# A change to a kernel

A Trainium2 kernel in raw Bass. Each change is traced through the code before it is run; then its result is given, and at the end why.

## The inputs

The reference program's inputs, by name, type and shape:

~~~text
L0_attn_x: float32 [8, 512, 256]
L0_attn_Wq: float32 [256, 256]
L0_attn_Wk: float32 [256, 256]
L0_attn_Wv: float32 [256, 256]
L0_attn_Wb: float32 [256, 4]
L0_attn_conv_q: float32 [256, 1, 4]
L0_attn_conv_k: float32 [256, 1, 4]
L0_attn_conv_v: float32 [256, 1, 4]
L0_attn_g: float32 [64]
L0_attn_Wo: float32 [256, 256]
L0_ffn_centroids: float32 [8, 256]
L0_ffn_ln_g: float32 [8, 256]
L0_ffn_ln_b: float32 [8, 256]
L0_ffn_w1: float32 [8, 256, 1024]
L0_ffn_b1: float32 [8, 1024]
L0_ffn_w2: float32 [8, 1024, 256]
L0_ffn_b2: float32 [8, 256]
~~~

## The kernel

This version passes the check below. Parts that the changes do not touch are left out, as marked.

~~~python
import concourse.bass as bass
from concourse import mybir
from contextlib import ExitStack
P = 128
D = 256
B, L = 8, 512
T = B * L
NT = T // P
TB = L // P
NH, HD = 4, 64
C = 64
NC = L // C
KS = 4
# ... lines 14 to 16 left out
EPS = 1e-5
LEVELS = [2, 4, 8, 16, 32]
NL = len(LEVELS)
CORR = B
# ... lines 21 to 27 left out
for _n, _w in (("ident", P), ("ones", P), ("head_ones", P),
               ("head_cols", 2), ("neg_upper", P), ("first_merge", P),
               ("merge", NL * P), ("minus_2i", P), ("tril_rows", B * CORR), ("earlier", P),
# ... lines 31 to 37 left out
for _n, _w in (("taps", 6 * KS), ("ln_g", E * 2), ("ln_b", E * 2), ("b1", E * FC), ("g", 1), ("cw", 2 * (E + NH))):
# ... lines 39 to 41 left out
def block_kernel(nc, x, con, ids, prm, wqkv, wo, w1, w2, b2, out):
# ... lines 43 to 45 left out
    with ctx:
        def sb(name, shape, dt=fp32):
            return ctx.enter_context(nc.sbuf_tensor(name, shape, dt))
        def sem(name):
            return ctx.enter_context(nc.semaphore(name))
# ... lines 51 to 56 left out
        def w1_of(slot, k, h):
            return W[:, bass.ds(slot * WE + (k * F + h * 512), 512)]
        def w2_of(slot, c):
            return W[:, bass.ds(slot * WE + (2 * F + c * D), D)]
# ... lines 61 to 67 left out
        def con_(name, lo=0, n=None):
            a, w = CON[name]
            return CO[:, a + lo:a + lo + (w if n is None else n)]
        def prm_(name, lo=0, n=None):
            a, w = PRM[name]
# ... lines 73 to 78 stand in the diff
        RS = sb("RS", [P, 4, NT])
        AB = sb("AB", [P, NT, E + NH])
        MX = sb("MX", [P, NT])
        ALPHA = sb("ALPHA", [P, NT])
        BETA = sb("BETA", [P, NT, NH])
# ... lines 84 to 87 left out
        XT = sb("XT", [P, 2, L])
        QKV = sb("QKV", [P, 6, L])
        KK = sb("KK", [P, TB, 3 * D])
        KTT = sb("KTT", [P, 4, L])
        RAW = [sb(f"RAW{i}", [P, KS - 1 + L]) for i in range(2)]
        SQ = sb("SQ", [P, 2, L])
# ... lines 94 to 100 stand in the diff
        KWU = sb("KWU", [P, 4, NC])
        KEEP = sb("KEEP", [P, 2, NC])
        SD = sb("SD", [P, 2, NC + 1])
# ... lines 104 to 116 stand in the diff
        HT = sb("HT", [P, FC, P])
        YO = sb("YO", [P, D])
        CUR = [sb(f"CUR{i}", [P, 1], i32) for i in range(2)]
        YT = [H[:, :, :].rearrange("p a b -> p (a b)").rearrange("p (t d) -> p t d", d=D),
              HT[:, :, :].rearrange("p a b -> p (a b)").rearrange("p (t d) -> p t d", d=D)]
        RT = [v[:, a, o:o + 256] for v in (Y2, YS) for a in range(2) for o in (0, 256)]
        RB = SQ[:, :, :].rearrange("p a b -> p (a b)")
        RSM = sb("RSM", [P, 3, E])
        SCR = sb("SCR", [P, 2, NT])
        PS = [ctx.enter_context(nc.psum_tensor(f"PS{i}", [P, 512], fp32)) for i in range(8)]
# ... lines 127 to 138 left out
        s_xt_stored = [sem(f"xt_stored{i}") for i in range(2)]
# ... lines 140 to 168 left out
        s_gates_ready = sem("gates_ready")
# ... lines 170 to 172 left out
        s_h_ps = sem("h_ps")
        s_xgt_ready = sem("xgt_ready")
        s_ht_ps = sem("ht_ps")
        s_y_ps = sem("y_ps")
        s_ht_dve = sem("ht_dve")
# ... lines 178 to 184 stand in the diff
        s_wu_done = sem("wu_done")
        s_t1_done = sem("t1_done")
        s_t1_read = sem("t1_read")
        s_kwu_ready = sem("kwu_ready")
        s_a_done = sem("a_done")
        s_a_masked = sem("a_masked")
        s_lt_ready = sem("lt_ready")
        s_xt_init = sem("xt_init")
        s_q8_k = sem("q8_k")
        s_q8_r = sem("q8_r")
        s_q8_kr = sem("q8_kr")
        s_lv1_done = sem("lv1_done")
# ... lines 197 to 203 stand in the diff
        s_pp_ready = sem("pp_ready")
        s_wu_read = sem("wu_read")
        s_keep_ready = sem("keep_ready")
        s_scan_ready = sem("scan_ready")
# ... lines 208 to 213 stand in the diff
        s_yn_r = sem("yn_r")
        s_o_ready = sem("o_ready")
        s_proj_done = sem("proj_done")
        s_ksq_ready = sem("ksq_ready")
        s_rstd_ln = sem("rstd_ln")
        s_aff_done = sem("aff_done")
# ... lines 220 to 228 stand in the diff
        s_x_init = sem("x_init")
        s_xy_ready = sem("xy_ready")
        s_lv2_done = sem("lv2_done")
        s_yn_done = sem("yn_done")
        s_yn_ln = sem("yn_ln")
        block = ctx.enter_context(nc.Block())
        rows = "(t p) d -> p t d"
        def chunks(ap, k=NC):
            return ap.rearrange("p h (n c) -> p h n c", n=k)
        def cols(v, half, s):
            return v.rearrange("p (n c) -> p n c", c=2 * s)[:, :, half * s:half * s + s]
        def is_block(j):
            return not isinstance(j, int) or 0 <= j < NBLK
        def parts_of(b):
            first, last = (isinstance(b, int) and b == n for n in (0, B - 1))
            js = [SETS * b + (FIRST_SETS - 1 - SETS + r) for r in range(SETS)]
            if first:
# ... lines 246 to 249 left out
            lo, hi = (FIRST_SLOT if first else 0), (SUM_SLOT - 3 if last else SLOTS)
# ... lines 251 to 258 left out
        def _(sp):
            sp.dma_start(CO[:, :], con).then_inc(s_ld_con, 16)
            for g in range(B):
                sp.dma_start(XX[:, g * TB:(g + 1) * TB, :],
                             x[g * L:(g + 1) * L, :].rearrange(rows, p=P)).then_inc(s_ld_x[g], 16)
# ... lines 264 to 274 left out
            def store_norms(i, h):
                sp.wait_ge(s_xn2_ready, 2 * i + h + 1)
                sp.sem_inc(s_wait_carrier, 1)
                sp.dma_start(ffn_rows[bass.ds((2 * i + h) * L, L), :].rearrange(rows, p=P),
# ... lines 279 to 281 left out
                for k in range(2):
                    sp.dma_start(xn_cols[k, :, bass.ds((2 * i + h) * L, L)], XTA[h][:, k, :]
                                 ).then_inc(s_xt_stored[h], 16)
# ... lines 285 to 313 left out
            def fetch(g):
                if g >= 2:
                    sp.wait_ge(s_out_stored[g % 2], 16 * (g // 2))
                sp.dma_start(YT[g % 2], expert_rows[g * L:(g + 1) * L, :].rearrange(rows, p=P)
# ... lines 318 to 320 left out
            for g in range(B):
                sp.wait_ge(s_summed, g + 1)
                sp.dma_start(out[g * L:(g + 1) * L, :].rearrange(rows, p=P), YT[g % 2]
# ... lines 324 to 329 left out
        def _(pool):
            for i in range(2):
                last = pool.memset(RAW[i][:, 0:KS - 1], 0.0)
# ... lines 333 to 335 left out
            def residual(i, h):
# ... lines 337 to 340 left out
                v = XX[:, bass.ds((2 * i + h) * TB, TB), :]
# ... lines 342 to 347 left out
            for t in range(NT):
                pool.indirect_dma_start(out=slot_token,
                                        out_offset=bass.IndirectOffsetOnAxis(ap=SLOT[:, t:t + 1], axis=0),
                                        in_=IDS[:, t:t + 1], in_offset=None).then_inc(s_slot_scattered, 16)
            def rows_of(j):
                pool.wait_ge(s_rows_in, 16 * j)
                pool.sem_inc(s_wait_carrier, 1)
                pool.tensor_copy(CUR[0][:, :], IDX[:, bass.ds(j, 1)]).then_inc(s_idx_cur[0], 1)
# ... lines 356 to 359 left out
                pool.indirect_dma_start(out=XG[:, :], out_offset=None, in_=ffn_rows,
                                        in_offset=bass.IndirectOffsetOnAxis(ap=CUR[0][:, 0:1], axis=0),
                                        bounds_check=T - 1, oob_is_err=False).then_inc(s_rows_in, 16)
            def put(j):
                pool.wait_ge(s_y_out, 16 * j)
                pool.sem_inc(s_wait_carrier, 1)
                pool.tensor_copy(CUR[1][:, :], IDX[:, bass.ds(j, 1)]).then_inc(s_idx_cur[1], 1)
# ... lines 367 to 370 left out
                pool.indirect_dma_start(out=expert_rows,
                                        out_offset=bass.IndirectOffsetOnAxis(ap=CUR[1][:, 0:1], axis=0),
# ... lines 373 to 390 left out
        def _(dve):
# ... lines 392 to 396 left out
            def tile_of(g, t):
                return XX[:, bass.ds(g * TB + t, 1), :].rearrange("p a d -> p (a d)")
# ... lines 399 to 408 left out
            def normalise(i, h):
# ... lines 410 to 412 left out
                for n in range(2):
                    ins = dve.scalar_tensor_tensor(RS[:, 2 + n, bass.ds(g * TB, TB)],
                                                   MV[h][:, :, 0], -1.0,
                                                   RS[:, n, bass.ds(g * TB, TB)], ALU.mult, ALU.mult)
                ins.then_inc(s_shift, 1)
                dve.wait_ge(s_shift, g + 1)
                if not (isinstance(i, int) and i == 0):
                    dve.wait_ge(s_xn_t, g - 1)
                    dve.wait_ge(s_xx_ready, g - 1)
                for t in range(TB):
                    ins = dve.tensor_scalar(XN[h][:, t, :], tile_of(g, t), RS[:, 0, bass.ds(g * TB + t, 1)],
                                            RS[:, 2, bass.ds(g * TB + t, 1)], ALU.mult, ALU.add)
# ... lines 425 to 446 left out
            rank8 = con_("rank8").unsqueeze(1).to_broadcast([P, NT, E])
            chain(dve.tensor_tensor(te[1], te[0], rank8, ALU.mult))
# ... lines 449 to 453 left out
            dve.reciprocal(ALPHA[:, :], ALPHA[:, :]).then_inc(s_gates_ready, 1)
            chain(dve.tensor_scalar(BETA[:, :, :], BETA[:, :, :], 1.0, None, ALU.add))
            dve.reciprocal(BETA[:, :, :], BETA[:, :, :]).then_inc(s_gates_ready, 1)
            dve.wait_ge(s_counts, 1)
            chain(dve.tensor_copy(et[3], PS[7][:, 0:256].rearrange("p (t e) -> p e t", e=E)))
            chain(dve.tensor_tensor_scan(RT[4], con_("not_first"), RT[3], 0.0, ALU.mult, ALU.add))
            total = et[4][:, :, NT - 1:NT]
            chain(dve.tensor_tensor(et[5], total.to_broadcast([P, E, NT]),
                                    con_("thresholds").rearrange("p (e k) -> p e k", e=E), ALU.is_gt))
            chain(dve.tensor_reduce(RSM[:, 0, :], et[5], AX, ALU.add))
            chain(dve.tensor_tensor_scan(RSM[:, 1, :], ones[:, 0:E], RSM[:, 0, :], 0.0, ALU.mult, ALU.add))
            chain(dve.tensor_tensor(RSM[:, 2, :], RSM[:, 1, :], RSM[:, 0, :], ALU.subtract))
            chain(dve.tensor_scalar(RSM[:, 2, :], RSM[:, 2, :], float(P), None, ALU.mult))
# ... lines 467 to 470 left out
            chain(dve.tensor_tensor(te[7], te[6], te[2], ALU.mult))
# ... lines 472 to 476 left out
            chain(dve.tensor_tensor(jb, con_("block_ids").rearrange("p (j e) -> p j e", e=E),
# ... lines 478 to 481 left out
            chain(dve.tensor_scalar(e3, eb, float(RING), float(-RING), ALU.is_ge, ALU.mult))
            chain(dve.tensor_scalar(e6, eb, float(2 * RING), float(-RING), ALU.is_ge, ALU.mult))
# ... lines 484 to 487 left out
            for k in range(2):
                dve.tensor_scalar(WOG[:, k, :], WOG[:, k, :], prm_("g"), None, ALU.mult).then_inc(s_wog_ready, 1)
            dve.sem_inc(s_finished, 1)
            def combine(g):
                dve.wait_ge(s_yt_in[g % 2], 16 * (g // 2) + 16)
                dve.wait_ge(s_base_ready, 2 * g + 2)
                for t in range(TB):
                    n = g * TB + t
                    ins = dve.scalar_tensor_tensor(YT[g % 2][:, t, :], YT[g % 2][:, t, :], ALPHA[:, n:n + 1],
                                                   XX[:, n, :], ALU.mult, ALU.add)
                ins.then_inc(s_summed, 1)
            def expert(j):
                return dve.value_load(EB[0:1, 0, bass.ds(j, 1)], min_val=0, max_val=E - 1)
            def rows_in(j):
# ... lines 502 to 504 left out
                for k in range(2):
                    ins = dve.tensor_scalar(XGT[:, k, :], PS[6][:, k * P:(k + 1) * P],
                                            PR[:, bass.ds(e * 2 + (PRM["ln_g"][0] + k), 1)],
                                            PR[:, bass.ds(e * 2 + (PRM["ln_b"][0] + k), 1)], ALU.mult, ALU.add)
                ins.then_inc(s_xgt_ready, 1)
            def relu(j):
# ... lines 511 to 513 left out
                for c in range(4, FC):
                    ins = dve.tensor_scalar(HT[:, c, :], PS[6][:, (c - 4) * P:(c - 3) * P],
                                            PR[:, bass.ds(e * FC + (PRM["b1"][0] + c), 1)], 0.0, ALU.add, ALU.max)
                ins.then_inc(s_ht_dve, 1)
            def finish(j):
# ... lines 519 to 521 left out
                dve.tensor_tensor(YO[:, :], PS[7][:, 0:D], B2[:, bass.ds(e, 1), :].rearrange("p a d -> p (a d)"),
                                  ALU.add).then_inc(s_finished, 1)
            def part(todo):
                for j, n in next(todo):
                    if n == 0 and is_block(j + 1):
                        rows_in(j + 1)
                    elif n == 1 and is_block(j - 1):
                        finish(j - 1)
                    elif n == 4 and is_block(j):
                        relu(j)
                    elif n == 6:
                        combine(j)
            def tap(f, m, j):
                if j == 0:
# ... lines 536 to 560 stand in the diff
                if first:
                    dve.wait_ge(s_xx_ready, B)
                    for h in range(2):
                        dve.wait_ge(s_xn2_stored[h], 16 * (B // 2))
                for p in range(2):
                    for t in (2 * p, 2 * p + 1):
                        dve.wait_ge(s_t1_done, 4 * b + t + 1)
                        ps = PS[(1, 3)[t % 2]]
                        kk = KK[:, t, 0:2 * D].rearrange("p (a h d) -> p a h d", a=2, h=NH)
                        for a in range(2):
                            dve.tensor_tensor(kk[:, a], ps[:, 0:D].rearrange("p (h d) -> p h d", h=NH),
                                              CF[:, t, a, :].unsqueeze(2).to_broadcast([P, NH, HD]), ALU.mult)
                        dve.tensor_tensor(KK[:, t, 2 * D:3 * D].rearrange("p (h d) -> p h d", h=NH),
                                          ps[:, D:2 * D].rearrange("p (h d) -> p h d", h=NH),
                                          BETA[:, bass.ds(b * TB + t, 1), :].rearrange("p a h -> p (a h)")
                                          .unsqueeze(2).to_broadcast([P, NH, HD]), ALU.mult
                                          ).then_inc(s_t1_read, 1)
                    for _ in range(4):
# ... lines 579 to 585 stand in the diff
                dve.wait_ge(s_a_masked, b + 1)
                dve.tensor_tensor(lt, lt, ident.unsqueeze(1).to_broadcast([P, TB, P]), ALU.add
                                  ).then_inc(s_lt_ready, 1)
                dve.wait_ge(s_lt_ready, b + 1)
                dve.tensor_tensor(XY[:, 1, :].rearrange("p (t c) -> p t c", c=P), lt,
                                  con_("first_merge").unsqueeze(1).to_broadcast([P, TB, P]), ALU.mult
                                  ).then_inc(s_xt_init, 1)
                for h in range(2):
                    ins = dve.tensor_tensor(Q8[1][:, h], q8[h], k8[h], ALU.mult)
                ins.then_inc(s_q8_k, 1)
                dve.wait_ge(s_q8_r, b + 1)
                dve.wait_ge(s_q8_k, b + 1)
                dve.tensor_tensor(Q8[1][:, :, :, :], Q8[1][:, :, :, :], Q8[2][:, :, :, :], ALU.mult
# ... lines 599 to 601 left out
                for l, s in enumerate(LEVELS):
                    dve.wait_ge(s_lv1_done, NL * b + l + 1)
                    dve.tensor_tensor(WV[:, :].rearrange("p (t c) -> p t c", c=P),
                                      PS[2][:, :].rearrange("p (t c) -> p t c", c=P),
                                      con_("merge", l * P, P).unsqueeze(1).to_broadcast([P, TB, P]), ALU.mult
                                      ).then_inc(s_lv1_read, 1)
                    part(todo)
                    if l == 1:
                        dve.wait_ge(s_a8_done, b + 1)
                        dve.tensor_tensor(A8[:, :, :], PS[3][:, 0:64].rearrange("p (n c) -> p n c", c=CORR),
                                          con_("tril_rows").rearrange("p (b c) -> p b c", b=B)
                                          [:, bass.ds(b, 1), :].to_broadcast([P, NC, CORR]), ALU.mult
                                          ).then_inc(s_a8_masked, 1)
                        dve.wait_ge(s_a8_masked, b + 1)
                        dve.wait_ge(s_q8_n, b + 1)
# ... lines 617 to 625 stand in the diff
                                         XY[:, 1, :].rearrange("p (t c) -> p t c", c=P), 3.0,
# ... lines 627 to 632 stand in the diff
                    if t or not first:
                        dve.wait_ge(s_kwu_ready, 4 * b + t - 1)
                    pp = PP[:, t % 2]
                    for a in range(2):
                        ins = dve.tensor_tensor(pp[:, 2 * a:2 * a + 2, :],
                                                ps[:, a * D:(a + 1) * D].rearrange("p (h c) -> p h c", h=2),
                                                KTT[:, 0:2, t * P:(t + 1) * P], ALU.mult)
                    ins.then_inc(s_pp_ready, 1)
                    dve.tensor_copy(WU8[:, :, 2 * t:2 * t + 2, :],
                                    ps.rearrange("p (c n k) -> p c n k", c=4, n=2)[:, :, :, 0:CORR]
# ... lines 643 to 648 left out
                dve.tensor_scalar(KEEP[:, :, :], KWU[:, 0:2, :], -1.0, 1.0, ALU.mult, ALU.add
                                  ).then_inc(s_keep_ready, 1)
                dve.wait_ge(s_keep_ready, b + 1)
                if first:
                    dve.wait_ge(s_sd_zero, 1)
                for h in range(2):
                    ins = dve.tensor_tensor_scan(SD[:, h, 1:NC + 1], KEEP[:, h, :], KWU[:, 2 + h, :], 0.0,
                                                 ALU.mult, ALU.add)
# ... lines 657 to 659 left out
                for h in range(2):
                    ins = dve.tensor_tensor(chunks(Y2[:, :, :])[:, h], chunks(QKV[:, 4:6, :])[:, h],
                                            SD[:, h, 0:NC].unsqueeze(2).to_broadcast([P, NC, C]), ALU.mult)
                ins.then_inc(s_y_ready, 1)
                sd8 = SD[:, :, 0:NC].unsqueeze(3).to_broadcast([P, 2, NC, CORR])
                dve.wait_ge(s_wu_read, 4 * b + 4)
                dve.tensor_tensor(Q8[5][:, :, :, :], WU8[:, 0:2], sd8, ALU.mult).then_inc(s_u8_b, 1)
                dve.wait_ge(s_u8_b, 3 * b + 1)
                dve.tensor_tensor(Q8[5][:, :, :, :], WU8[:, 2:4], Q8[5][:, :, :, :], ALU.subtract
                                  ).then_inc(s_u8_b, 1)
                dve.wait_ge(s_u8_b, 3 * b + 2)
                dve.wait_ge(s_u8_a, b + 1)
                dve.tensor_tensor(Q8[5][:, :, :, :], Q8[5][:, :, :, :], Q8[4][:, :, :, :], ALU.mult
# ... lines 673 to 675 left out
                y8 = chunks(Y2[:, :, :])
                for h in range(2):
                    ins = dve.tensor_tensor(y8[:, h, :, 0:CORR], y8[:, h, :, 0:CORR], Q8[5][:, h], ALU.add)
                ins.then_inc(s_y_fixed, 1)
                part(todo)
                part(todo)
                dve.wait_ge(s_ysq_ready, b + 1)
# ... lines 683 to 698 stand in the diff
                    dve.wait_ge(s_wo_done, 2 * b + u + 1)
                    v = XX[:, bass.ds(b * TB + 2 * u, 2), :]
                    dve.tensor_tensor(v, PS[(1, 3)[u]][:, :].rearrange("p (t d) -> p t d", t=2), v, ALU.add
                                      ).then_inc(s_base_ready, 1)
            dve.wait_ge(s_pads_zeroed, 1)
# ... lines 704 to 709 stand in the diff
            with dve.Fori(1, B - 2) as b:
                back(b, True)
            back(B - 2, True)
            back(B - 1, False)
            combine(B - 1)
        @block.scalar
        def _(act):
            log_exp = "natural_log_exp_and_others"
            act.preload_act_table_set(log_exp)
            act.wait_ge(s_ld_con, 16)
            def load_xt(f):
                if not (isinstance(f, int) and f == 0):
                    act.wait_ge(s_proj_done, 6 * f)
                for k in range(2):
                    act.dma_start(XT[:, k, :], xn_cols[k, :, bass.ds(f * L, L)]).then_inc(s_xt_in, 16)
            def project(f, m):
                n = 6 * f + m
                act.wait_ge(s_proj_done, n + 1)
                if not (isinstance(f, int) and f == 0 and m < 2):
                    act.wait_ge(s_conv, (KS - 1) * (n - 1))
# ... lines 730 to 740 stand in the diff
                act.sem_inc(s_wait_carrier, 1)
                var = MV[h][:, :, 1]
                act.activation(RS[:, 0, bass.ds(g * TB, TB)], var, ACT.Ln, bias=eps)
                act.activation(RS[:, 1, bass.ds(g * TB, TB)], var, ACT.Ln, scale=1.0 + EPS, bias=eps_sq
                               ).then_inc(s_rstd_ln, 1)
                act.wait_ge(s_rstd_ln, g + 1)
                act.sem_inc(s_wait_carrier, 1)
                act.activation(RS[:, 0:2, bass.ds(g * TB, TB)], RS[:, 0:2, bass.ds(g * TB, TB)], ACT.Exp,
                               scale=-0.5).then_inc(s_rstd, 1)
            def norms(i, h):
                late = not (isinstance(i, int) and i == 0)
# ... lines 752 to 756 left out
                for t in range(TB):
                    ins = act.activation(XN2[h][:, t, :], XX[:, bass.ds(g * TB + t, 1), :]
                                         .rearrange("p a d -> p (a d)"), ACT.Identity,
                                         scale=RS[:, 1, bass.ds(g * TB + t, 1)],
                                         bias=RS[:, 3, bass.ds(g * TB + t, 1)])
                ins.then_inc(s_xn2_ready, 1)
                act.wait_ge(s_xn_t, g + 1)
                if late:
                    act.wait_ge(s_aff_done, g - 1)
                    act.wait_ge(s_xt_stored[h], 32 * i)
                for k in range(2):
                    ins = act.activation(XTA[h][:, k, :], PS[2 * h + k][:, :], ACT.Copy)
# ... lines 769 to 771 left out
            def affinities(g, h):
                act.wait_ge(s_aff_done, g + 1)
                act.activation(AB[:, bass.ds(g * TB, TB), :],
                               PS[4 + h][:, 0:TB * (E + NH)].rearrange("p (t n) -> p t n", t=TB), ACT.Copy
# ... lines 776 to 786 left out
            act.wait_ge(s_xt_stored[0], 32)
# ... lines 788 to 793 left out
            project(0, 0)
            act.wait_ge(s_route_a, 1)
            act.wait_ge(s_ab_ready, B)
            act.activation(ALPHA[:, :], MX[:, :], ACT.Exp, scale=-1.0).then_inc(s_gate_exp, 1)
            act.activation(BETA[:, :, :], AB[:, :, E:E + NH], ACT.Exp, scale=-1.0).then_inc(s_gate_exp, 1)
            def hidden(j, h):
                act.wait_ge(s_h_ps, 2 * j + h + 1)
                if not (isinstance(j, int) and j == 0):
                    act.wait_ge(s_ht_ps, 2 * j + h - 1)
                act.activation(H[:, h, :], PS[4 + h][:, :], ACT.Copy).then_inc(s_h_act, 1)
            def relu(j):
                e = act.value_load(EB[0:1, 0, bass.ds(j, 1)], min_val=0, max_val=E - 1)
                act.wait_ge(s_ht_ps, 2 * j + 1)
                act.wait_ge(s_y_ps, j)
                for c in range(4):
                    ins = act.activation(HT[:, c, :], PS[6][:, c * P:(c + 1) * P], ACT.Relu,
                                         bias=PR[:, bass.ds(e * FC + (PRM["b1"][0] + c), 1)])
                ins.then_inc(s_ht_act, 1)
            def part(todo):
                for j, n in next(todo):
                    if n == 2 and is_block(j):
                        relu(j)
                    elif n == 3 and is_block(j + 1):
                        hidden(j + 1, 0)
                    elif n == 5 and is_block(j + 1):
                        hidden(j + 1, 1)
            def silu_kv(f):
                act.wait_ge(s_conv, (KS - 1) * (6 * f + 4))
# ... lines 822 to 853 stand in the diff
                    part(todo)
                    part(todo)
                    for t in (2 * p, 2 * p + 1):
                        act.wait_ge(s_t2_done, 4 * b + t + 1)
                        act.activation(KTT[:, :, t * P:(t + 1) * P],
                                       PS[(1, 3)[t % 2]][:, :].rearrange("p (c t) -> p c t", c=4), ACT.Copy
                                       ).then_inc(s_t2_read, 1)
                    part(todo)
                    part(todo)
                part(todo)
# ... lines 864 to 869 stand in the diff
                    act.wait_ge(s_lv2_done, NL * b + l + 1)
                    nb = L // (2 * s)
                    if l < NL - 1:
                        out_ = bass.AP(XY, 0, [[2 * L, P], [L + s, 2], [2 * s, nb], [1, s]])
                        act.activation(out_, PS[2][:, :].rearrange("p (x n c) -> p x n c", x=2, c=s), ACT.Copy
                                       ).then_inc(s_lv2_read, 1)
                    else:
# ... lines 877 to 884 stand in the diff
                if more:
                    silu_kv(f)
                for _ in range(TB - 1):
                    part(todo)
                act.wait_ge(s_y_fixed, b + 1)
# ... lines 890 to 896 stand in the diff
                for h in range(2):
                    act.wait_ge(s_yn_done, 2 * b + h + 1)
                    act.activation(YS[:, h, :], PS[2 + h][:, :], ACT.Ln).then_inc(s_yn_ln, 1)
# ... lines 900 to 924 stand in the diff
                back(b, True)
            back(B - 2, True)
            back(B - 1, False)
        @block.tensor
        def _(pe):
            pe.wait_ge(s_ld_con, 16)
            pe.wait_ge(s_ld_prm, 16)
            def columns(i, h):
                g = 2 * i + h
                pe.wait_ge(s_xn_ready, g + 1)
                if not (isinstance(i, int) and i == 0):
# ... lines 936 to 941 left out
            def affinities(i, h):
                g = 2 * i + h
                n = E + NH
                pe.wait_ge(s_xt_ready, g + 1)
                if not (isinstance(i, int) and i == 0):
                    pe.wait_ge(s_ab_ready, g - 1)
                for t in range(TB):
                    for k in range(2):
                        ins = pe.matmul(PS[4 + h][:, t * n:(t + 1) * n], XTA[h][:, k, t * P:(t + 1) * P],
# ... lines 951 to 961 left out
            def rows_t(j):
                pe.wait_ge(s_rows_in, 16 * j + 16)
                if not (isinstance(j, int) and j == 0):
# ... lines 965 to 968 left out
            def slot_of(j):
                return pe.value_load(EB[0:1, 1, bass.ds(j, 1)], min_val=0, max_val=RING - 1)
            def up(j, h):
                slot = slot_of(j)
                if h == 0:
                    e = pe.value_load(EB[0:1, 0, bass.ds(j, 1)], min_val=0, max_val=E - 1)
                    pe.wait_ge(s_w_ready, e + 1)
                    pe.wait_ge(s_xgt_ready, j + 1)
                if not (isinstance(j, int) and j == 0):
# ... lines 978 to 1001 left out
            def part(todo):
                for j, n in next(todo):
                    if n == 0:
                        if is_block(j + 1):
                            rows_t(j + 1)
                        if is_block(j - 1):
                            down(j - 1, 0)
                    elif n == 1 and is_block(j - 1):
                        down(j - 1, 1)
                    elif n in (2, 4) and is_block(j):
                        turn(j, (n - 2) // 2)
                    elif n in (3, 5) and is_block(j + 1):
                        up(j + 1, (n - 3) // 2)
# ... lines 1015 to 1045 stand in the diff
                            pe.wait_ge(s_t2_read, 4 * b + t - 1)
                        for c in range(4):
                            ins = pe.transpose(PS[(1, 3)[t % 2]][:, c * P:(c + 1) * P],
                                               QKV[:, c, t * P:(t + 1) * P], ident)
                        ins.then_inc(s_t1_done, 1)
                    part(todo)
                    part(todo)
                    for t in (2 * p, 2 * p + 1):
                        pe.wait_ge(s_t1_read, 4 * b + t + 1)
# ... lines 1055 to 1061 left out
                for t in range(TB):
                    sl = slice(t * P, (t + 1) * P)
                    for h in range(2):
                        ins = pe.matmul(PS[1][:, sl], KTT[:, h, sl], KTT[:, 2 + h, sl], start=(h == 0), stop=(h == 1))
                ins.then_inc(s_a_done, 1)
                part(todo)
                part(todo)
                pe.wait_ge(s_xt_init, b + 1)
                for t in range(TB):
# ... lines 1071 to 1081 stand in the diff
                        sl = slice(t * P, (t + 1) * P)
                        ins = pe.matmul(PS[2][:, sl], LT[:, sl], XY[:, 0, sl], start=True, stop=True)
                    ins.then_inc(s_lv1_done, 1)
                    if l == 0:
                        pe.wait_ge(s_q8_kr, b + 1)
                        for h in range(2):
# ... lines 1088 to 1095 stand in the diff
                    for x in range(2) if l < NL - 1 else (1,):
                        for t in range(TB):
                            o = PS[2][:, (x * TB + t) * 64:(x * TB + t + 1) * 64]
                            wv = WV[:, t * P:(t + 1) * P]
                            if x == 0:
                                ins = pe.matmul(o.rearrange("p (n c) -> p n c", n=nb), XY[:, 1, t * P:(t + 1) * P],
                                                cols(wv, 0, s), start=True, stop=True)
                            else:
# ... lines 1104 to 1111 stand in the diff
                for t in range(TB):
                    if t == 0:
                        pe.wait_ge(s_a8_masked, b + 1)
                    elif t > 1:
                        pe.wait_ge(s_wu_read, 4 * b + t - 1)
                    for c in range(4):
                        ins = pe.matmul(PS[(3, 1)[t % 2]][:, c * P:(c + 1) * P],
                                        KK[:, t, (2 + c) * P:(3 + c) * P], WV[:, t * P:(t + 1) * P],
# ... lines 1120 to 1128 stand in the diff
                pe.wait_ge(s_wu_read, 4 * b + 4)
# ... lines 1130 to 1139 stand in the diff
                    for t in (2 * u, 2 * u + 1):
                        for h in range(2):
                            ins = pe.matmul(PS[(1, 3)[u]][:, (t % 2) * D:(t % 2 + 1) * D],
                                            Y2[:, h, t * P:(t + 1) * P], WOG[:, h, :],
                                            start=(h == 0), stop=(h == 1))
# ... lines 1145 to 1149 left out
            for k in range(2):
                project(0, 0, k)
            pe.wait_ge(s_route_a, 2)
            pe.wait_ge(s_ab_ready, B)
            pe.matmul(PS[6][:, 0:256], con_("earlier"), RT[2], start=True, stop=True)
            pe.matmul(PS[7][:, 0:256], ones, RT[2], start=True, stop=True).then_inc(s_counts, 1)
            for m in range(1, 6):
                for k in range(2):
# ... lines 1158 to 1163 stand in the diff
            back(B - 2, True)
            back(B - 1, False)
def constants():
    import numpy as np
    p = np.arange(P)[:, None]
# ... lines 1169 to 1171 left out
    parts = {
        "ident": np.eye(P), "ones": np.ones((P, P)), "head_ones": same_head,
        "head_cols": (p // HD == np.arange(2)[None, :]),
        "neg_upper": -lower.T,
        "minus_2i": -2.0 * np.eye(P),
        "tril_rows": np.tile((np.arange(CORR)[None, :] <= np.arange(B)[:, None]).reshape(1, -1), (P, 1)),
# ... lines 1178 to 1182 left out
        "eps": np.full((P, 1), EPS), "eps_sq": np.full((P, 1), EPS * EPS),
# ... lines 1184 to 1193 left out
def kernel(L0_attn_x, L0_attn_Wq, L0_attn_Wk, L0_attn_Wv, L0_attn_Wb, L0_attn_conv_q, L0_attn_conv_k,
# ... lines 1195 to 1202 left out
    taps = np.concatenate([np.asarray(w).reshape(2, P, KS).transpose(1, 0, 2).reshape(P, 2 * KS)
                           for w in (L0_attn_conv_k, L0_attn_conv_v, L0_attn_conv_q)], 1)
    cw = np.concatenate([np.asarray(L0_ffn_centroids).T, np.asarray(L0_attn_Wb)], 1)
    prm = np.concatenate([taps, by_part(L0_ffn_ln_g, 2), by_part(L0_ffn_ln_b, 2), by_part(L0_ffn_b1, FC),
                          np.tile(np.asarray(L0_attn_g), 2).reshape(P, 1),
                          cw.reshape(2, P, E + NH).transpose(1, 0, 2).reshape(P, -1)], 1)
# ... lines 1209 to 1219 left out
    return r.results[0]["out"].reshape(B, L, D)
~~~

## The check

Each version is built for the chip and then run in the instruction-level simulator with its race detector on. The run must end, and the outputs must be finite and agree with the reference within bounds. A version can fail by a data race, a semaphore race, a deadlock, NaN or inf, wrong values, a read of memory that it has not written, or a refusal by the build. The simulator fills memory that was never written with NaN and refuses most reads of bytes that still belong to an earlier tile.

## Change 1, to the kernel above

~~~diff
--- before.py
+++ after.py
@@ -73,6 +73,8 @@
             return PR[:, a + lo:a + lo + (w if n is None else n)]
         ident, ones, eps = con_("ident"), con_("ones"), con_("eps")
         eps_sq = con_("eps_sq")
+        def conv_of(m):
+            return QKV[:, m, :] if m < 4 else QC[:, m - 4, :]
         CW = prm_("cw").rearrange("p (k n) -> p k n", k=2)
         ST = [sb(f"ST{h}", [P, TB, 6]) for h in range(2)]
         MV = [sb(f"MV{h}", [P, TB, 2]) for h in range(2)]
@@ -94,7 +96,8 @@
         YS = sb("YS", [P, 2, L])
         RK = sb("RK", [P, TB, NH])
         CF = sb("CF", [P, TB, 2, NH])
-        LL = sb("LL", [P, 2, L])
+        LT = sb("LT", [P, L])
+        QC = sb("QC", [P, 2, L])
         XY = sb("XY", [P, 2, L])
         WV = sb("WV", [P, L])
         WU8 = sb("WU8", [P, 4, NC, CORR])
@@ -104,13 +107,12 @@
         Y2 = sb("Y2", [P, 2, L])
         Q8 = [sb(f"Q8_{i}", [P, 2, NC, CORR]) for i in range(6)]
         A8 = sb("A8", [P, NC, CORR])
-        PP = LL[:, :, :].rearrange("p a (c t) -> p a c t", t=P)
-        LT = LL[:, 1, :]
+        PP = XY[:, :, :].rearrange("p a (c t) -> p a c t", t=P)
         KKf = KK[:, :, :].rearrange("p t c -> p (t c)")
         XN = [KKf[:, h * TB * D:(h + 1) * TB * D].rearrange("p (t d) -> p t d", d=D) for h in range(2)]
         XN2 = [KKf[:, 2 * TB * D:3 * TB * D].rearrange("p (t d) -> p t d", d=D),
                KTT[:, 0:2, :].rearrange("p c t -> p (c t)").rearrange("p (t d) -> p t d", d=D)]
-        XTA = [KTT[:, 2:4, :], LL[:, :, :]]
+        XTA = [KTT[:, 2:4, :], QC[:, :, :]]
         XG = sb("XG", [P, D])
         XGT = sb("XGT", [P, 2, P])
         H = sb("H", [P, 2, 512])
@@ -178,7 +180,7 @@
         s_proj_read = sem("proj_read")
         s_conv = sem("conv")
         s_silu_q = sem("silu_q")
-        s_y_fixed = sem("y_fixed")
+        s_q8_n = sem("q8_n")
         s_q8_sq = sem("q8_sq")
         s_k_rn = sem("k_rn")
         s_coef = sem("coef")
@@ -197,7 +199,6 @@
         s_lv1_read = sem("lv1_read")
         s_a8_done = sem("a8_done")
         s_a8_masked = sem("a8_masked")
-        s_q8_n = sem("q8_n")
         s_u8_a = sem("u8_a")
         s_lv2_read = sem("lv2_read")
         s_tt_ready = sem("tt_ready")
@@ -208,6 +209,7 @@
         s_wo_done = sem("wo_done")
         s_y_ready = sem("y_ready")
         s_u8_b = sem("u8_b")
+        s_y_fixed = sem("y_fixed")
         s_ysq_ready = sem("ysq_ready")
         s_qsq_ready = sem("qsq_ready")
         s_ys_ready = sem("ys_ready")
@@ -220,9 +222,8 @@
         s_h_act = sem("h_act")
         s_ht_act = sem("ht_act")
         s_silu_kv = sem("silu_kv")
-        s_ssk_done = sem("ssk_done")
+        s_head_ss = sem("head_ss")
         s_k_ln = sem("k_ln")
-        s_q8_ss = sem("q8_ss")
         s_q8_ln = sem("q8_ln")
         s_t2_done = sem("t2_done")
         s_t2_read = sem("t2_read")
@@ -536,25 +537,26 @@
                     dve.wait_ge(s_proj_read, 6 * f + m + 1)
                 else:
                     dve.wait_ge(s_conv, (6 * f + m) * (KS - 1) + j)
-                v = QKV[:, m, :]
+                v = conv_of(m)
                 dve.scalar_tensor_tensor(v, RAW[m % 2][:, j:j + L], prm_("taps", m * KS + j, 1), v,
                                          ALU.mult, ALU.add).then_inc(s_conv, 1)
+            def q8_squares(f):
+                dve.wait_ge(s_silu_q, f + 1)
+                dve.wait_ge(s_q8_n, f)
+                for h in range(2):
+                    q8 = chunks(QKV[:, 4:6, :])[:, h, :, 0:CORR]
+                    ins = dve.tensor_tensor(Q8[0][:, h], q8, q8, ALU.mult)
+                ins.then_inc(s_q8_sq, 1)
+            def coefficients(f):
+                dve.wait_ge(s_k_rn, f + 1)
+                dve.tensor_tensor(CF[:, :, 1, :], CF[:, :, 0, :], BETA[:, bass.ds(f * TB, TB), :], ALU.mult
+                                  ).then_inc(s_coef, 1)
             def back(b, more):
                 f = b + 1
                 first = isinstance(b, int) and b == 0
                 todo = parts_of(b)
-                dve.wait_ge(s_silu_q, b + 1)
-                dve.wait_ge(s_y_fixed, b)
                 q8 = [chunks(QKV[:, 4:6, :])[:, h, :, 0:CORR] for h in range(2)]
                 k8 = [chunks(KTT[:, 0:2, :])[:, h, :, 0:CORR] for h in range(2)]
-                for h in range(2):
-                    ins = dve.tensor_tensor(Q8[0][:, h], q8[h], q8[h], ALU.mult)
-                ins.then_inc(s_q8_sq, 1)
-                dve.wait_ge(s_k_rn, b + 1)
-                if first:
-                    dve.wait_ge(s_gates_ready, 2)
-                beta = BETA[:, bass.ds(b * TB, TB), :]
-                dve.tensor_tensor(CF[:, :, 1, :], CF[:, :, 0, :], beta, ALU.mult).then_inc(s_coef, 1)
                 part(todo)
                 dve.wait_ge(s_coef, b + 1)
                 dve.wait_ge(s_wu_done, 4 * b)
@@ -579,7 +581,7 @@
                         part(todo)
                 dve.wait_ge(s_kwu_ready, 4 * b)
                 dve.wait_ge(s_a_done, b + 1)
-                lt = LT.rearrange("p (t c) -> p t c", c=P)
+                lt = LT[:, :].rearrange("p (t c) -> p t c", c=P)
                 dve.tensor_tensor(lt, PS[1][:, :].rearrange("p (t c) -> p t c", c=P),
                                   con_("neg_upper").unsqueeze(1).to_broadcast([P, TB, P]), ALU.mult
                                   ).then_inc(s_a_masked, 1)
@@ -617,9 +619,9 @@
                         for h in range(2):
                             ins = dve.tensor_tensor(Q8[4][:, h], Q8[3][:, h], A8[:, :, :], ALU.mult)
                         ins.then_inc(s_u8_a, 1)
-                    if more and l:
+                    if more:
                         for j in range(KS - 1):
-                            tap(f, l - 1, j)
+                            tap(f, l, j)
                     part(todo)
                 dve.wait_ge(s_lv2_read, NL * b + NL)
                 dve.scalar_tensor_tensor(WV[:, :].rearrange("p (t c) -> p t c", c=P),
@@ -627,6 +629,9 @@
                                          con_("minus_2i").unsqueeze(1).to_broadcast([P, TB, P]),
                                          ALU.mult, ALU.add).then_inc(s_tt_ready, 1)
                 part(todo)
+                if more:
+                    for j in range(KS - 1):
+                        tap(f, 5, j)
                 for t in range(TB):
                     dve.wait_ge(s_wu_done, 4 * b + t + 1)
                     ps = PS[(3, 1)[t % 2]][:, :]
@@ -683,16 +688,14 @@
                 dve.wait_ge(s_qsq_ready, b + 1)
                 dve.tensor_tensor(YS[:, :, :], YS[:, :, :], SQ[:, :, :], ALU.add).then_inc(s_ys_ready, 1)
                 if more:
-                    for j in range(KS - 1):
-                        tap(f, 4, j)
+                    q8_squares(f)
                 part(todo)
                 part(todo)
                 for h in range(2):
                     dve.wait_ge(s_yn_r, 2 * b + h + 1)
                     dve.tensor_tensor(Y2[:, h, :], Y2[:, h, :], YS[:, h, :], ALU.mult).then_inc(s_o_ready, 1)
                 if more:
-                    for j in range(KS - 1):
-                        tap(f, 5, j)
+                    coefficients(f)
                 part(todo)
                 part(todo)
                 for u in range(2):
@@ -704,6 +707,9 @@
             for m in range(6):
                 for j in range(KS - 1):
                     tap(0, m, j)
+            q8_squares(0)
+            dve.wait_ge(s_gates_ready, 2)
+            coefficients(0)
             dve.wait_ge(s_eblk_ready, 3)
             dve.wait_ge(s_ld_b2, 16)
             back(0, True)
@@ -730,11 +736,8 @@
                 if m == 0:
                     act.wait_ge(s_t1_done, 4 * f)
                     act.wait_ge(s_ksq_ready, f)
-                if m == 4:
-                    act.wait_ge(s_y_fixed, f)
-                    act.wait_ge(s_qsq_ready, f)
                 act.activation(RAW[m % 2][:, KS - 1:KS - 1 + L], PS[0][:, :], ACT.Copy)
-                act.activation(QKV[:, m, :], PS[0][:, :], ACT.Copy, scale=prm_("taps", m * KS + KS - 1, 1)
+                act.activation(conv_of(m), PS[0][:, :], ACT.Copy, scale=prm_("taps", m * KS + KS - 1, 1)
                                ).then_inc(s_proj_read, 1)
             def scales(g, h):
                 act.wait_ge(s_stats, 2 * g + 2)
@@ -822,32 +825,31 @@
                 act.activation(QKV[:, 0:4, :], QKV[:, 0:4, :], ACT.Silu).then_inc(s_silu_kv, 1)
             def silu_q(f):
                 act.wait_ge(s_conv, (KS - 1) * (6 * f + 6))
-                act.activation(QKV[:, 4:6, :], QKV[:, 4:6, :], ACT.Silu).then_inc(s_silu_q, 1)
+                act.wait_ge(s_y_fixed, f)
+                act.activation(QKV[:, 4:6, :], QC[:, :, :], ACT.Silu).then_inc(s_silu_q, 1)
             def squares_k(f):
                 act.wait_ge(s_silu_kv, f + 1)
                 act.wait_ge(s_ys_ready, f)
                 act.activation(SQ[:, :, :], QKV[:, 0:2, :], ACT.Square).then_inc(s_ksq_ready, 1)
+            def head(f):
+                act.wait_ge(s_head_ss, f + 1)
+                act.wait_ge(s_k_rn, f)
+                act.activation(RK[:, :, :], PS[0][:, 0:TB * NH].rearrange("p (t h) -> p t h", t=TB), ACT.Ln
+                               ).then_inc(s_k_ln, 1)
+                act.wait_ge(s_u8_a, f)
+                act.activation(Q8[0][:, :, :, :], PS[0][:, P:2 * P].rearrange("p (h n c) -> p h n c", h=2, n=NC),
+                               ACT.Ln).then_inc(s_q8_ln, 1)
+                act.wait_ge(s_k_ln, f + 1)
+                act.wait_ge(s_t1_read, 4 * f)
+                act.activation(CF[:, :, 0, :], RK[:, :, :], ACT.Exp, scale=-0.5).then_inc(s_k_rn, 1)
+                act.wait_ge(s_q8_ln, f + 1)
+                act.activation(Q8[2][:, :, :, :], Q8[0][:, :, :, :], ACT.Exp, scale=-0.5).then_inc(s_q8_r, 1)
+                act.activation(Q8[3][:, :, :, :], Q8[0][:, :, :, :], ACT.Exp, scale=0.5).then_inc(s_q8_n, 1)
+                act.wait_ge(s_silu_q, f + 1)
+                act.activation(SQ[:, :, :], QKV[:, 4:6, :], ACT.Square, scale=EPS ** 0.5).then_inc(s_qsq_ready, 1)
             def back(b, more):
                 f = b + 1
                 todo = parts_of(b)
-                act.preload_act_table_set(log_exp)
-                act.wait_ge(s_ssk_done, b + 1)
-                act.wait_ge(s_k_rn, b)
-                act.activation(RK[:, :, :], PS[2][:, 0:TB * NH].rearrange("p (t h) -> p t h", t=TB), ACT.Ln
-                               ).then_inc(s_k_ln, 1)
-                act.wait_ge(s_k_ln, b + 1)
-                act.wait_ge(s_t1_read, 4 * b)
-                act.activation(CF[:, :, 0, :], RK[:, :, :], ACT.Exp, scale=-0.5).then_inc(s_k_rn, 1)
-                act.wait_ge(s_q8_ss, b + 1)
-                act.wait_ge(s_q8_n, b)
-                act.wait_ge(s_u8_a, b)
-                act.activation(Q8[0][:, :, :, :], PS[3][:, 0:128].rearrange("p (h n c) -> p h n c", h=2, n=NC),
-                               ACT.Ln).then_inc(s_q8_ln, 1)
-                act.wait_ge(s_q8_ln, b + 1)
-                act.activation(Q8[2][:, :, :, :], Q8[0][:, :, :, :], ACT.Exp, scale=-0.5).then_inc(s_q8_r, 1)
-                act.activation(Q8[3][:, :, :, :], Q8[0][:, :, :, :], ACT.Exp, scale=0.5).then_inc(s_q8_n, 1)
-                act.wait_ge(s_silu_q, b + 1)
-                act.activation(SQ[:, :, :], QKV[:, 4:6, :], ACT.Square, scale=EPS ** 0.5).then_inc(s_qsq_ready, 1)
                 part(todo)
                 act.wait_ge(s_kwu_ready, 4 * b)
                 for p in range(2):
@@ -864,6 +866,8 @@
                 part(todo)
                 act.wait_ge(s_x_init, b + 1)
                 act.activation(XY[:, 0, :], PS[3][:, :], ACT.Copy).then_inc(s_xy_ready, 1)
+                if more:
+                    project(f, 0)
                 part(todo)
                 for l, s in enumerate(LEVELS):
                     part(todo)
@@ -877,8 +881,8 @@
                         act.activation(XY[:, 1, :].rearrange("p (n c) -> p n c", c=2 * s)[:, :, s:2 * s],
                                        PS[2][:, L // 2:L].rearrange("p (n c) -> p n c", c=s), ACT.Copy
                                        ).then_inc(s_lv2_read, 1)
-                    if more and l < 4:
-                        project(f, l)
+                    if more:
+                        project(f, l + 1)
                     part(todo)
                 part(todo)
                 part(todo)
@@ -890,7 +894,8 @@
                 act.wait_ge(s_o_ready, 2 * b)
                 act.activation(YS[:, :, :], Y2[:, :, :], ACT.Square, scale=HD ** -0.5).then_inc(s_ysq_ready, 1)
                 if more:
-                    project(f, 4)
+                    silu_q(f)
+                    squares_k(f)
                 part(todo)
                 part(todo)
                 act.preload_act_table_set(log_exp)
@@ -900,25 +905,23 @@
                     act.wait_ge(s_yn_ln, 2 * b + h + 1)
                     act.activation(YS[:, h, :], YS[:, h, :], ACT.Exp, scale=-0.5).then_inc(s_yn_r, 1)
                 if more:
-                    project(f, 5)
+                    head(f)
                     if not (isinstance(b, int) and b == B - 2):
                         load_xt(f + 1)
                 part(todo)
                 part(todo)
-                if more:
-                    squares_k(f)
-                part(todo)
-                part(todo)
-                if more:
-                    silu_q(f)
+                part(todo)
+                part(todo)
             for m in range(1, 6):
                 project(0, m)
             for h in range(2):
                 act.wait_ge(s_xt_stored[h], 32 * (B // 2))
             load_xt(1)
             silu_kv(0)
+            silu_q(0)
             squares_k(0)
-            silu_q(0)
+            act.preload_act_table_set(log_exp)
+            head(0)
             act.wait_ge(s_eblk_ready, 3)
             back(0, True)
             with act.Fori(1, B - 2) as b:
@@ -1015,31 +1018,31 @@
             def project(f, m, k):
                 if k == 0:
                     pe.wait_ge(s_proj_read, 6 * f + m)
+                    if m == 0 and not (isinstance(f, int) and f == 0):
+                        pe.wait_ge(s_k_ln, f)
+                        pe.wait_ge(s_q8_ln, f)
                     if m == 0:
                         pe.wait_ge(s_xt_in, 32 * f + 32)
                 ins = pe.matmul(PS[0][:, :], WQKV[:, k, m * P:(m + 1) * P], XT[:, k, :],
                                 start=(k == 0), stop=(k == 1))
                 if k:
                     ins.then_inc(s_proj_done, 1)
+            def head(f):
+                pe.wait_ge(s_ksq_ready, f + 1)
+                pe.wait_ge(s_q8_sq, f + 1)
+                pe.wait_ge(s_proj_read, 6 * f + 6)
+                for t in range(TB):
+                    for h in range(2):
+                        pe.matmul(PS[0][:, t * NH + 2 * h:t * NH + 2 * h + 2], SQ[:, h, t * P:(t + 1) * P],
+                                  con_("head_cols"), start=True, stop=True)
+                pe.matmul(PS[0][:, P:2 * P], con_("head_ones"), Q8[0][:, :, :, :].rearrange("p h n c -> p (h n c)"),
+                          start=True, stop=True).then_inc(s_head_ss, 1)
             def back(b, more):
                 f = b + 1
-                first = isinstance(b, int) and b == 0
                 todo = parts_of(b)
-                pe.wait_ge(s_ksq_ready, b + 1)
-                pe.wait_ge(s_lv2_read, NL * b)
-                pe.wait_ge(s_yn_ln, 2 * b)
-                for t in range(TB):
-                    for h in range(2):
-                        ins = pe.matmul(PS[2][:, t * NH + 2 * h:t * NH + 2 * h + 2], SQ[:, h, t * P:(t + 1) * P],
-                                        con_("head_cols"), start=True, stop=True)
-                ins.then_inc(s_ssk_done, 1)
-                pe.wait_ge(s_q8_sq, b + 1)
+                part(todo)
+                pe.wait_ge(s_silu_kv, b + 1)
                 pe.wait_ge(s_base_ready, 2 * b)
-                pe.matmul(PS[3][:, 0:128], con_("head_ones"), Q8[0][:, :, :, :].rearrange("p h n c -> p (h n c)"),
-                          start=True, stop=True).then_inc(s_q8_ss, 1)
-                part(todo)
-                pe.wait_ge(s_silu_kv, b + 1)
-                pe.wait_ge(s_q8_ln, b + 1)
                 for p in range(2):
                     for t in (2 * p, 2 * p + 1):
                         if p:
@@ -1071,11 +1074,14 @@
                     sl = slice(t * P, (t + 1) * P)
                     ins = pe.transpose(PS[3][:, sl], XY[:, 1, sl], ident)
                 ins.then_inc(s_x_init, 1)
+                if more:
+                    project(f, 0, 0)
+                    project(f, 0, 1)
                 part(todo)
                 for l, s in enumerate(LEVELS):
                     if l == 0:
                         pe.wait_ge(s_xy_ready, b + 1)
-                        pe.wait_ge(s_k_ln, b + 1)
+                        pe.wait_ge(s_yn_ln, 2 * b)
                     else:
                         pe.wait_ge(s_lv2_read, NL * b + l)
                     for t in range(TB):
@@ -1088,8 +1094,8 @@
                             ins = pe.matmul(PS[3][:, 0:64], ones, Q8[1][:, h].rearrange("p n c -> p (n c)"),
                                             start=(h == 0), stop=(h == 1))
                         ins.then_inc(s_a8_done, 1)
-                    if more and l < 4:
-                        project(f, l, 0)
+                    if more:
+                        project(f, l + 1, 0)
                     part(todo)
                     pe.wait_ge(s_lv1_read, NL * b + l + 1)
                     nb = P // (2 * s)
@@ -1104,8 +1110,8 @@
                                 ins = pe.matmul(o.rearrange("p (n c) -> p n c", n=nb), wv,
                                                 cols(XY[:, 1, t * P:(t + 1) * P], 1, s), start=True, stop=True)
                     ins.then_inc(s_lv2_done, 1)
-                    if more and l < 4:
-                        project(f, l, 1)
+                    if more:
+                        project(f, l + 1, 1)
                     part(todo)
                 part(todo)
                 pe.wait_ge(s_tt_ready, b + 1)
@@ -1120,9 +1126,6 @@
                                         start=True, stop=True)
                     ins.then_inc(s_wu_done, 1)
                     part(todo)
-                if more:
-                    project(f, 4, 0)
-                    project(f, 4, 1)
                 part(todo)
                 part(todo)
                 pe.wait_ge(s_ys_ready, b + 1)
@@ -1130,10 +1133,9 @@
                 for h in range(2):
                     pe.matmul(PS[2 + h][:, :], con_("head_ones"), YS[:, h, :], start=True, stop=True
                               ).then_inc(s_yn_done, 1)
+                part(todo)
                 if more:
-                    project(f, 5, 0)
-                    project(f, 5, 1)
-                part(todo)
+                    head(f)
                 part(todo)
                 pe.wait_ge(s_o_ready, 2 * b + 2)
                 for u in range(2):
@@ -1158,6 +1160,7 @@
                     project(0, m, k)
             pe.wait_ge(s_wog_ready, 2)
             pe.wait_ge(s_eblk_ready, 3)
+            head(0)
             back(0, True)
             with pe.Fori(1, B - 2) as b:
                 back(b, True)
~~~

### Trace

1. Inventory in diff order.
- `conv_of(m)`: QKV planes 0..3, QC planes 0..1 for m = 4, 5.
- `LL` is replaced by `LT` [P,512] and `QC` [P,2,512]; `PP` becomes a view of XY; `XTA[1]` becomes QC.
- Semaphore declarations: `s_q8_n` and `s_y_fixed` move, `s_head_ss` replaces `s_ssk_done` and `s_q8_ss`.
- DVE: `tap` uses conv_of; `q8_squares` and `coefficients` are split out and run a block ahead; taps shift to m = l, with m = 5 after `s_tt_ready`.
- ACT: project drops the m == 4 waits; `silu_q` reads QC and writes QKV 4:6; `head` reads PS[0]; project(f, 0) moves before the levels.
- PE: `head` writes PS[0]; project(f, 0) waits for `s_k_ln` and `s_q8_ln`; level 0 waits for `s_yn_ln`.
- Prologues call head(0), q8_squares(0), coefficients(0).

2. Space. Fp32 LT plus QC is 2048 + 4096 bytes per partition against 4096 for LL: growth 2048. The total cannot be formed from the printed lines.

3. PP over XY. Does PP at t = 0 destroy a live XY[:, 0]? Its last PE read is `LT[:, sl], XY[:, 0, sl]` at level 4. ACT's final lv2_read follows lv2_done, and DVE waits for `s_lv2_read, NL * b + NL`. XY[:, 1] is read by DVE for WV; its `s_tt_ready` increment precedes the WU matmuls, and DVE waits for `s_wu_done` before PP. In block b+1 both DVE and ACT wait for `s_kwu_ready` at four per earlier block before rewriting XY. Closed, as far as the omitted kwu producer permits.

4. Projection counts, b = 0, f = 1. PE project(1, 0) waits for proj_read 6, k_ln 1 and q8_ln 1, all met by head(0). ACT project(1, 0) waits for proj_done 7, t1_done 4 and ksq_ready 1. At l = 0 DVE tap(1, 0, 0) needs proj_read 7, which that call supplies. ACT project(1, 1), n = 7, needs conv 18, complete from f = 0. At l = 1, n = 8 needs conv 21, reached by taps m = 0. At l = 4, n = 11 needs conv 30, reached by taps m = 3. DVE taps m = 5 then need proj_read 12, issued by ACT at l = 4. At b = 3 the constants become 24 + m and the same offsets hold. At b = 7, more is False. No cycle.

5. Does head(f) block its own inputs? For b = 0: ACT increments ysq_ready to 1, and silu_q(1) waits for conv 36 and y_fixed 1. squares_k(1) waits for ys_ready 1, which DVE gives using qsq_ready 1 from head(0). DVE q8_squares(1) waits for silu_q 2 and q8_n 1. PE, after the yn matmuls, waits for ksq_ready 2, q8_sq 2, proj_read 12. ACT finishes yn, then waits for head_ss 2; DVE finishes o_ready, then waits for k_rn 2. PE waits for o_ready 2 only after head. The b = 6 call repeats this with 7s and 8s. Closed by DVE running q8_squares before its yn_r and k_rn waits, and ACT running silu_q and squares_k before its head_ss wait.

6. Buffers of head. SQ for f is written after ys_ready f and rewritten with q squares after head_ss. Q8[0] is rewritten by DVE after q8_n f. Q8[2] and Q8[3] are rewritten after u8_a f, later than their DVE readers. CF plane 0 waits for t1_read 4f. PS[0] is written after proj_read 6f+6 and reused after both Ln reads. PS[2] at level 0 is released by `s_yn_ln, 2 * b`. Closed.

7. QC in steady state. ACT reads QC in silu_q(f) and overwrites it at project(f+1, 4) after its own wait for `s_silu_q` at f + 1 in head(f), and DVE's taps are covered by the conv wait. The write of QKV 4:6 waits for `s_y_fixed, f`, after DVE's last q read. Closed.

8. QC at the start. It is also XTA[1]. ACT writes it in norms: `act.activation(XTA[h][:, k, :], PS[2 * h + k]...)`. PE reads it in affinities, and DMA reads it in `sp.dma_start(xn_cols[k, ...], XTA[h][:, k, :]).then_inc(s_xt_stored[h], 16)`. B = 8 means four uses of h = 1 and two DMAs each, so s_xt_stored[1] ends at 128. In norms at i = 3, ACT waits for `32 * i` = 96 before refilling; this covers only the first three uses.

9. Next writer of those bytes: project(0, 4), through `act.activation(conv_of(m), PS[0]...)`. In ACT's order come `wait_ge(s_xt_stored[0], 32)`, project(0, 0), waits for route_a 1 and ab_ready 8, gate exps, then `for m in range(1, 6): project(0, m)`. Only after this loop comes `act.wait_ge(s_xt_stored[h], 32 * (B // 2))`, value 128. Before the change LL had no writer among the printed convolution lines, so the late wait sufficed; now QC plane 0 is written at m = 4 and plane 1 at m = 5.

10. Does another chain order the last store before m = 4? ab_ready 8 proves that PE finished reading XTA[1], not that DMA did. project(0, 4) needs proj_done 5 and conv 9. The PE side needs xt_in 32, loaded after the first h = 0 store. The printed DVE waits before its taps, s_counts and pads_zeroed among them, do not name s_xt_stored; its xn2_stored waits are inside back(0) and concern XN2. The Trainium skill's DMA page says completion is not FIFO per issuing engine and only a full semaphore count shows that all data has moved; xt_in 32 is the count of ACT's loads into XT, not of SP's stores from XTA[1], so it does not help.

11. ACT lines 788 to 793, SP lines 285 to 313 and the producer of s_pads_zeroed are left out. A wait for s_xt_stored[1] at 128 there would close the question; no printed line supplies one.

12. Prologue cycle check. PE waits for wog_ready 2 and eblk_ready 3 before head(0), while DVE holds in coefficients(0). wog_ready is incremented before the taps. The producers of eblk_ready are omitted; DVE itself waits for it afterwards, which points to work outside that hold. No cycle is shown.

13. Weighing: steady-state counts, PSUM handovers and head buffers close. The opening fault remains: project(0, 4) and project(0, 5) overwrite QC while the final XTA[1] stores may still read it, with the covering wait placed after both writes. The forecast is a data race on QC, in the prologue before back(0); the reservation is the unprinted lines.

Verdict before the run: it fails with a data race (chance of passing: 27 in 100).

### Result

The version failed with a data race.

~~~text
RaceCondition: Single-core race (core 0)
WRITE(QC) without proper synchronization with prior op READ(QC) that updates xt_stored1 to 112, but this WRITE only waited on xt_stored1 >= 96. The prior op is SDMA packets on HWDGE queue of SP (qSPDynamicHW) engines 0,1,2,3,4,5,6,7,8,9,10,11,12,13,14,15 (#36 on engine 0).
Prior Instruction I-126 :  SP DMACopy out=[dt.float32@xn_cols_set:R[SP_tmp_124][[4096, 128], [1, 512]], R64[SP_bcreg1_lo:SP_bcreg1_hi]] in=[dt.float32@QC_set:[[1024, 128], [1, 512]], R64[SP_bcreg1_lo:SP_bcreg1_hi]] queue=qSPDynamicHW mode=Copy oob_is_err=True cce_op=AluOpType.bypass single_packet=False ant_dge_precooked=True  update:S[xt_stored1]+=16
Current Instruction I-3705 : ACT Activation out=[dt.float32@QC_set:[[1024, 128], [1, 512]]] in=[dt.float32@PS0_set:[[512, 128], [1, 512]], 0, dt.float32@PR_set+19:[[145, 128], [1, 1]], 0] func=ActivationFunctionType.Copy  update:S[proj_read]++1
~~~

## Trying a fix

Steps 8 and 9 found this fault. The DMACopy reading QC is the first last-use XTA[1] store, taking xt_stored1 to 112; ACT's counted wait is the 96 from norms. The existing wait for 128 must precede project(0, 4), and placing it before the loop also covers plane 1.

~~~diff
--- before.py
+++ after.py
@@ -913,8 +913,8 @@
                 part(todo)
                 part(todo)
+            for h in range(2):
+                act.wait_ge(s_xt_stored[h], 32 * (B // 2))
             for m in range(1, 6):
                 project(0, m)
-            for h in range(2):
-                act.wait_ge(s_xt_stored[h], 32 * (B // 2))
             load_xt(1)
             silu_kv(0)
~~~

At 128 both stores of all four h = 1 uses have landed, so neither QC plane can be overwritten during a store. No count changes. The final stores depend on norms work that ACT has already issued, so the earlier wait should form no cycle, though the SP lines between are left out. The main risk is a second fault hidden behind the first, in PS[0], XY or Q8 reuse; the printed waits for those appear to close. Chance of passing: 80 in 100.

The patched version passed the check.

The run confirms that waiting for 128 before the projections orders both QC writes behind the stores; the patched version was not run on a chip. This cures the fault and keeps the change. It adds more order than needed: `project(0, 1)` to `project(0, 3)` do not write QC and now wait too. The h = 1 wait could stand just before `project(0, 4)`, and the h = 0 wait, whose stores read `XTA[0]` and no byte of QC, need not move. That no cycle forms was partly a guess at left-out SP lines; the run, which ended, bears it out.

## Why change 1 failed

The deciding rule is in the Trainium skill's DMA page: only the full semaphore count shows that all engines have landed their data.

The passing kernel projected into QKV. LL was first rewritten in `back(0)`, behind `silu_kv(0)`, which ACT issues after the full wait. On a chip the order of change 1 is exposed too, since ACT could overwrite bytes before the store into `xn_cols` reads them; whether timing hides it was not run.

The trace in hindsight. The forecast was right, by the right cause, and steps 8 and 9 decided it. Step 11 left open a wait in the omitted ACT and SP lines; the message settles it for ACT's count on this semaphore. Step 3 leaned on the omitted producer of `s_kwu_ready` and step 12 on those of `s_eblk_ready`; the patched version leaves both unchanged, and its run passes. No second fault appeared behind the first.

To carry over. When a buffer that aliases a DMA source gains an earlier writer, recompute the full completion count of the last store and check that the new writer, not only the old one, is ordered after a wait for that count, on its own engine or through a chain of waits.
